# A change to a kernel

A Trainium2 kernel in raw Bass. Each change is traced through the code before it is run; then its result is given, and at the end why.

## The inputs

From the reference program:

~~~python
kernel_name = 'mk_gnn_preln_d1_gnn_r8_870089'
_drawn_inputs = setup_inputs
def setup_inputs(seed: int=0):
    np.random.seed(seed)
    _w = jnp.asarray
    def _rec_inputs():
        import jax
        import jax.numpy as jnp
        _gk = jax.random.key(seed)
        x = -0.000202 + 1 * jax.random.normal(jax.random.fold_in(_gk, 1), (6250, 128), jnp.float32)
        src = jax.random.randint(jax.random.fold_in(_gk, 2), (200000,), 0, 6250, jnp.int32)
        dst = jnp.minimum((6250 * jax.random.uniform(jax.random.fold_in(_gk, 3), (200000,)) ** 2.0).astype(jnp.int32), 49999)
        _o = jnp.argsort(dst, stable=True)
        src = src[_o]
        dst = dst[_o]
        edge_type_30 = jax.random.randint(jax.random.fold_in(_gk, 12), (200000,), 0, 30, jnp.int32)
        return (x, src, dst, edge_type_30)
    x, src, dst, edge_type_30 = _rec_inputs()
    def _L0_gnn_setup():
        import jax, jax.numpy as jnp
        import numpy as np
        N_NODES = 6250
        N_EDGES = 75000
        D_IN = 128
        D_OUT = 128
        NUM_REL = 10
        key = jax.random.key(seed)
        k_x, k_ei, k_et, k_w, k_b = jax.random.split(key, 5)
        x = jax.random.normal(k_x, (N_NODES, D_IN), dtype=jnp.float32)
        edge_index = jax.random.randint(k_ei, (2, N_EDGES), 0, N_NODES, dtype=jnp.int64)
        edge_types = jax.random.randint(k_et, (N_EDGES,), 0, 3 * NUM_REL, dtype=jnp.int64)
        bound = 1.0 / np.sqrt(D_IN)
        W = jax.random.uniform(k_w, (3, D_IN, D_OUT), minval=-bound, maxval=bound, dtype=jnp.float32)
        b = jax.random.uniform(k_b, (3, D_OUT), minval=-bound, maxval=bound, dtype=jnp.float32)
        return {'x': x, 'edge_index': edge_index, 'edge_types': edge_types, 'W': W, 'b': b}
    _L0_gnn_all = _L0_gnn_setup()
    _L0_gnn_in = {k: v for k, v in _L0_gnn_all.items() if k in ('W', 'b')}
    del _L0_gnn_all
    return {'x': x, 'src': src, 'dst': dst, 'edge_type_30': edge_type_30, 'L0_gnn_W': _L0_gnn_in['W'], 'L0_gnn_b': _L0_gnn_in['b']}
def setup_inputs(seed=0):
    import zlib
    import numpy as np
    out = dict(_drawn_inputs(seed))
    spreads = {}
    factors = {'L0_gnn_b': 3.052}
    for name, (base, spread) in spreads.items():
        noise = np.random.default_rng([zlib.crc32(name.encode()), seed]).standard_normal(out[name].shape)
        drawn = base * np.exp(spread * noise) if base else spread * noise
        out[name] = jnp.asarray(drawn.astype(out[name].dtype))
    for name, factor in factors.items():
        out[name] = (out[name] * factor).astype(out[name].dtype)
    return out
~~~

## The kernel

This version passes the check below. Lines that stand in the diff are not repeated here, as marked.

~~~python
from contextlib import ExitStack
import concourse.bass as bass
from concourse import mybir
F32 = mybir.dt.float32
BF16 = mybir.dt.bfloat16
I32 = mybir.dt.int32
ALU = mybir.AluOpType
ACT = mybir.ActivationFunctionType
# ... lines 9 to 15 stand in the diff
def kernel_body(
    nc: bass.Bass,
    x: bass.AP,
    src: bass.AP,
    dst: bass.AP,
    edge_type: bass.AP,
    W: bass.AP,
    b: bass.AP,
    out: bass.AP,
):
    N, D = x.shape
    E = src.shape[0]
    R = W.shape[0]
    RD = R * D
    BLOCKS = -(-N // P)
    NPAD = BLOCKS * P
    LAST_ROWS = N - (BLOCKS - 1) * P
    TILES = -(-E // P)
    LAST_EDGES = E - (TILES - 1) * P
    GROUPS = TILES // GROUP
    TAIL = TILES - GROUPS * GROUP
    assert GROUPS % RING == 0 and 0 < TAIL < GROUP and D == P
    SLABS = -(-TILES // P)
# ... lines 39 to 44 stand in the diff
    assert BLOCKS % XCH == 0
    CH = BLOCKS // XCH
    table = nc.dram_tensor("node_table", (R * NPAD, D), F32, kind="Internal").ap()
    with ExitStack() as ctx:
        def sb(name, shape, dt):
            return ctx.enter_context(nc.sbuf_tensor(name, shape, dt))
        def ps(name, shape, dt=F32):
            return ctx.enter_context(nc.psum_tensor(name, shape, dt))
# ... lines 53 to 64 stand in the diff
        b3 = sb("b3", [3, RD], F32)
        b_rest = sb("b_rest", [3, RD], F32)
        b_part = sb("b_part", [3, 3, RD], BF16)
        b_sum = sb("b_sum", [3, RD], F32)
        b_split = sb("b_split", [3, RD], BF16)
        ones3 = sb("ones3", [3, P], BF16)
        ident = sb("ident", [P, P], F32)
# ... lines 72 to 80 stand in the diff
        dst_col = sb("dst_col", [P, SLABS * P], F32)
        tile_min = sb("tile_min", [P, SLABS], F32)
        tile_max = sb("tile_max", [P, SLABS], F32)
        NG = GROUPS + 1
        edge_ends = sb("edge_ends", [1, 2, NG], F32)
# ... lines 86 to 115 stand in the diff
        centred = sem("centred")
        turned = sem("turned")
        relu_made = sem("relu_made")
        projected = sem("projected")
        y_copied = sem("y_copied")
        y_stored = [sem(f"y_stored{i}") for i in range(YBUF)]
# ... lines 122 to 127 stand in the diff
        sums_zeroed = sem("sums_zeroed")
        gathered = [sem(f"gathered{i}") for i in range(RING)]
        tail_gathered = sem("tail_gathered")
# ... lines 131 to 141 stand in the diff
        x_blocks = x[0:(BLOCKS - 1) * P, :].rearrange("(w p) f -> p w f", p=P)
# ... lines 143 to 167 stand in the diff
                    y_stored[w % YBUF], 16)
            for c in range(CH):
                sp.wait_ge(result_made, c + 1)
                w0, w1 = c * XCH, (c + 1) * XCH
                if c < CH - 1:
                    sp.dma_start(out_blocks[:, w0:w1, :], x_sb[:, w0:w1, :]).then_inc(result_stored, 16)
                else:
                    sp.dma_start(out_blocks[:, w0:w1 - 1, :], x_sb[:, w0:w1 - 1, :]).then_inc(result_stored, 16)
                    sp.dma_start(out[N - LAST_ROWS:N, :], x_sb[0:LAST_ROWS, w1 - 1, :]).then_inc(result_stored, 16)
            sp.wait_ge(result_stored, 16 * (CH + 1))
        @block.gpsimd
        def _(pool):
            pool.memset(x_sb[:, BLOCKS - 1, :], 0.0).then_inc(pads_set, 1)
            for rows in (src_rows, dst_rows, type_rows):
                pool.memset(rows[:, FULL_SLABS, :], 0).then_inc(pads_set, 1)
            pool.memset(ident[:, :], 0.0).then_inc(ident_made, 1)
# ... lines 184 to 200 stand in the diff
            pool.memset(sums[:, :, :], 0.0).then_inc(sums_zeroed, 1)
            def gather(slot, j, rows, landed):
                pool.indirect_dma_start(
                    msg[0:rows, slot, j, 0:D], None, table,
# ... lines 205 to 210 stand in the diff
                    pool.wait_ge(slots_free, r * RING + s + 1)
                    pool.sem_inc(groups_begun, 1)
                    for j in range(GROUP):
                        gather(s, j, P, gathered[s])
            pool.wait_ge(slots_free, GROUPS + 1)
            pool.wait_ge(idx_copied, GROUPS + 1)
            for j in range(TAIL):
                gather(0, j, P if j < TAIL - 1 else LAST_EDGES, tail_gathered)
        @block.scalar
        def _(act):
# ... lines 221 to 239 stand in the diff
                        act.wait_ge(projected, w - 1)
                    act.activation(hT[:, w % 2, :], ps_t[w % 2][:, :], ACT.Relu).then_inc(relu_made, 1)
                if w >= 1:
                    v = w - 1
                    act.wait_ge(projected, v + 1)
# ... lines 245 to 321 stand in the diff
            sum_windows(GROUPS, 0, tail_gathered, 16 * TAIL, TAIL, LAST_EDGES)
        @block.vector
        def _(dve):
            dve.memset(ones3[:, :], 1.0).then_inc(b_steps, 1)
            dve.wait_ge(consts_landed, 64)
            dve.wait_ge(ident_made, 2)
            dve.tensor_copy(b_part[:, 0, :], b3[:, :]).then_inc(b_steps, 1)
            dve.wait_ge(b_steps, 2)
            dve.tensor_tensor(b_rest[:, :], b3[:, :], b_part[:, 0, :], ALU.subtract).then_inc(b_steps, 1)
            dve.wait_ge(b_steps, 3)
            dve.tensor_copy(b_part[:, 1, :], b_rest[:, :]).then_inc(b_steps, 1)
            dve.wait_ge(b_steps, 4)
            dve.tensor_tensor(b_part[:, 2, :], b_rest[:, :], b_part[:, 1, :], ALU.subtract).then_inc(b_steps, 1)
            dve.wait_ge(b_steps, 5)
            dve.tensor_scalar(b_sum[:, :], b_part[:, 0, :], ident[0:3, 0:1], None, ALU.mult).then_inc(b_steps, 1)
            for i in (1, 2):
                dve.wait_ge(b_steps, 5 + i)
                dve.scalar_tensor_tensor(out=b_sum[:, :], in0=b_part[:, i, :], scalar=ident[0:3, i:i + 1],
# ... lines 340 to 437 stand in the diff
    import numpy as _np
    import concourse.bacc as _bacc
    from concourse import mybir as _mybir
    from concourse.bass_utils import run_bass_kernel_spmd as _run
    nc = _bacc.Bacc("TRN2", target_bir_lowering=False, num_devices=1)
    arrays, args = {}, []
    for name in _INS:
        a = _np.ascontiguousarray(inputs[name])
        arrays[f"in_{name}_dram"] = a
        args.append(nc.dram_tensor(f"in_{name}_dram", a.shape, _mybir.dt.from_np(a.dtype), kind="ExternalInput").ap())
    for i, (shape, dtype) in enumerate(_OUTS):
        dt = _mybir.dt.from_np(_np.dtype(dtype))
        args.append(nc.dram_tensor(f"out_{i}_dram", shape, dt, kind="ExternalOutput").ap())
    kernel_body(nc, *args)
    r = _run(nc, [arrays], core_ids=[0])
    got = tuple(r.results[0][f"out_{i}_dram"] for i in range(len(_OUTS)))
    return got[0]
~~~

## The check

Each version is built for the chip and then run in the instruction-level simulator with its race detector on. The run must end, and the outputs must be finite and agree with the reference within bounds. A version can fail by a data race, a semaphore race, a deadlock, NaN or inf, wrong values, a read of memory that it has not written, or a refusal by the build. The simulator fills memory that was never written with NaN and refuses most reads of bytes that still belong to an earlier tile.

## Change 1, to the kernel above

~~~diff
--- before.py
+++ after.py
@@ -9,7 +9,7 @@
 AX_X = mybir.AxisListType.X
 P = 128
 GROUP = 8
-RING = 5
+RING = 3
 REL_EDGE = 10
 EPS = 1e-5
 YBUF = 4
@@ -39,6 +39,9 @@
     FULL_SLABS = TILES // P
     REST_TILES = TILES - FULL_SLABS * P - 1
     DA = D + 1
+    NBUF = 8
+    ROWS_AT, DST_AT = 2, 5
+    DVE_SHARE = 2
     TPP = 4
     XCH = 7
     SLABS_E = -(-SLABS // TPP)
@@ -53,12 +56,12 @@
         def sem(name):
             return ctx.enter_context(nc.semaphore(name))
         x_sb = sb("x_sb", [P, BLOCKS, D], F32)
-        stats = sb("stats", [P, XCH, 6], F32)
+        stats = sb("stats", [P, BLOCKS, 6], F32)
         mv = sb("mv", [P, BLOCKS, 2], F32)
         var_eps = sb("var_eps", [P, BLOCKS], F32)
         std = sb("std", [P, BLOCKS], F32)
         rstd = sb("rstd", [P, BLOCKS], F32)
-        normed = sb("normed", [P, 4, D], F32)
+        normed = sb("normed", [P, NBUF, D], F32)
         hT = sb("hT", [P, 2, P], F32)
         y_sb = sb("y_sb", [P, YBUF, RD], F32)
         w_sb = sb("w_sb", [P, R, D], F32)
@@ -72,9 +75,8 @@
         src_rows = sb("src_rows", [P, SLABS, P], I32)
         dst_rows = sb("dst_rows", [P, SLABS, P], I32)
         type_rows = sb("type_rows", [P, SLABS, P], I32)
-        row_rows = sb("row_rows", [P, SLABS, P], I32)
-        rowf_rows = sb("rowf_rows", [P, SLABS, P], F32)
-        shift_rows = sb("shift_rows", [P, SLABS, P], I32)
+        rel_rows = sb("rel_rows", [P, SLABS, P], F32)
+        row_rows = sb("row_rows", [P, SLABS, P], F32)
         dstf_rows = sb("dstf_rows", [P, SLABS, P], F32)
         row_idx = sb("row_idx", [P, SLABS * P], I32)
         idx_ring = sb("idx_ring", [P, RING, GROUP], I32)
@@ -86,30 +88,36 @@
         ends_int = sb("ends_int", [1, 2, NG], I32)
         win_ends = sb("win_ends", [1, 2, NG], I32)
         win_count = sb("win_count", [1, NG], F32)
-        win_upto = sb("win_upto", [1, NG], F32)
+        extras = sb("extras", [1, NG], F32)
+        extras_upto = sb("extras_upto", [1, NG], F32)
         zeros1 = sb("zeros1", [1, NG], F32)
         plan = sb("plan", [1, NG, 3], I32)
         iota = sb("iota", [P, NPAD], F32)
-        onehot = sb("onehot", [P, GROUP, P], F32)
+        onehot = sb("onehot", [P, RING, GROUP, P], F32)
+        onehot_x = sb("onehot_x", [P, GROUP, P], F32)
         msg = sb("msg", [P, RING, GROUP, DA], F32)
         sums = sb("sums", [P, BLOCKS, DA], F32)
         deg = sb("deg", [P, BLOCKS], F32)
         rdeg = sb("rdeg", [P, BLOCKS], F32)
-        mean = sb("mean", [P, XCH, D], F32)
         ps_t = [ps(f"ps_t{i}", [P, P]) for i in range(2)]
         ps_y = [ps(f"ps_y{i}", [P, RD]) for i in range(2)]
         ps_e = [ps(f"ps_e{i}", [P, TPP * P]) for i in range(2)]
-        ps_sum = ps("ps_sum", [P, DA])
+        ps_first = [bank[:, 0:DA] for bank in (ps_y[0], ps_y[1], ps_e[0])]
+        ps_x = ps("ps_x", [P, DA])
         x_landed = [sem(f"x_landed{c}") for c in range(CH)]
         pads_set = sem("pads_set")
-        edges_landed = sem("edges_landed")
+        rows_landed = sem("rows_landed")
+        dst_landed = sem("dst_landed")
         consts_landed = sem("consts_landed")
         ident_made = sem("ident_made")
         iota_made = sem("iota_made")
         rows_made = sem("rows_made")
+        rows_turned = sem("rows_turned")
+        rows_copied = sem("rows_copied")
         b_steps = sem("b_steps")
         ends_made = sem("ends_made")
         stats_made = sem("stats_made")
+        mv_made = sem("mv_made")
         var_made = sem("var_made")
         std_made = sem("std_made")
         rstd_made = sem("rstd_made")
@@ -122,6 +130,7 @@
         edges_turned = sem("edges_turned")
         edges_copied = sem("edges_copied")
         ends_turned = sem("ends_turned")
+        ends_reduced = sem("ends_reduced")
         plan_steps = sem("plan_steps")
         plan_made = sem("plan_made")
         ones_set = sem("ones_set")
@@ -131,11 +140,15 @@
         groups_begun = sem("groups_begun")
         idx_copied = sem("idx_copied")
         slots_free = sem("slots_free")
+        first_added = sem("first_added")
+        extra_added = sem("extra_added")
         onehot_made = sem("onehot_made")
-        window_summed = sem("window_summed")
-        window_added = sem("window_added")
+        first_summed = sem("first_summed")
+        extra_made = sem("extra_made")
+        extra_summed = sem("extra_summed")
         rdeg_made = sem("rdeg_made")
         mean_made = sem("mean_made")
+        mean_scaled = sem("mean_scaled")
         result_made = sem("result_made")
         result_stored = sem("result_stored")
         block = ctx.enter_context(nc.Block())
@@ -143,25 +156,33 @@
         out_blocks = out[0:(BLOCKS - 1) * P, :].rearrange("(w p) f -> p w f", p=P)
         table_rows = table.rearrange("(g w p) f -> w p g f", g=R, p=P)
         PADS = 4
-        def edge_loads(eng, sb_rows, dram, twice):
+        def edge_loads(eng, sb_rows, dram, twice, landed):
             eng.dma_start(sb_rows[:, 0:FULL_SLABS, :],
-                          dram[0:FULL_SLABS * P * P].rearrange("(s p e) -> p s e", p=P, e=P)).then_inc(edges_landed, 16)
+                          dram[0:FULL_SLABS * P * P].rearrange("(s p e) -> p s e", p=P, e=P)).then_inc(landed, 16)
             rest = FULL_SLABS * P * P
             eng.dma_start(sb_rows[0:REST_TILES, FULL_SLABS, :],
-                          dram[rest:rest + REST_TILES * P].rearrange("(p e) -> p e", e=P)).then_inc(edges_landed, 16)
+                          dram[rest:rest + REST_TILES * P].rearrange("(p e) -> p e", e=P)).then_inc(landed, 16)
             last = dram[E - LAST_EDGES:E].rearrange("(a e) -> a e", a=1)
-            eng.dma_start(sb_rows[REST_TILES:REST_TILES + 1, FULL_SLABS, 0:LAST_EDGES], last).then_inc(edges_landed, 16)
+            eng.dma_start(sb_rows[REST_TILES:REST_TILES + 1, FULL_SLABS, 0:LAST_EDGES], last).then_inc(landed, 16)
             if twice:
                 eng.dma_start(sb_rows[REST_TILES:REST_TILES + 1, FULL_SLABS, LAST_EDGES:2 * LAST_EDGES],
-                              last).then_inc(edges_landed, 16)
+                              last).then_inc(landed, 16)
         assert 2 * LAST_EDGES == P
-        EDGE_DMAS = 10
         @block.sync
         def _(sp):
             sp.wait_ge(pads_set, PADS)
-            edge_loads(sp, dst_rows, dst, True)
-            edge_loads(sp, src_rows, src, False)
-            edge_loads(sp, type_rows, edge_type, False)
+            for c in range(CH):
+                w0, w1 = c * XCH, (c + 1) * XCH
+                if c < CH - 1:
+                    sp.dma_start(x_sb[:, w0:w1, :], x_blocks[:, w0:w1, :]).then_inc(x_landed[c], 16)
+                else:
+                    sp.dma_start(x_sb[:, w0:w1 - 1, :], x_blocks[:, w0:w1 - 1, :]).then_inc(x_landed[c], 16)
+                    sp.dma_start(x_sb[0:LAST_ROWS, w1 - 1, :], x[N - LAST_ROWS:N, :]).then_inc(x_landed[c], 16)
+                if c == 1:
+                    edge_loads(sp, type_rows, edge_type, False, rows_landed)
+                    edge_loads(sp, src_rows, src, False, rows_landed)
+                if c == 3:
+                    edge_loads(sp, dst_rows, dst, True, dst_landed)
             for w in range(BLOCKS):
                 sp.wait_ge(y_copied, w + 1)
                 sp.dma_start(table_rows[w], y_sb[:, w % YBUF, :].rearrange("p (g f) -> p g f", g=R)).then_inc(
@@ -184,17 +205,6 @@
             pool.wait_ge(ident_made, 1)
             pool.affine_select(out=ident[:, :], in_=ident[:, :], compare_op=ALU.not_equal, fill=1.0,
                                base=0, pattern=[[-1, P]], channel_multiplier=1).then_inc(ident_made, 1)
-            pool.wait_ge(edges_landed, 16 * EDGE_DMAS)
-            pool.tensor_scalar(row_rows[:, :, :], type_rows[:, :, :], float(REL_EDGE), float(NPAD),
-                               ALU.is_ge, ALU.mult).then_inc(rows_made, 1)
-            pool.tensor_scalar(shift_rows[:, :, :], type_rows[:, :, :], float(2 * REL_EDGE), float(NPAD),
-                               ALU.is_ge, ALU.mult).then_inc(rows_made, 1)
-            pool.wait_ge(rows_made, 2)
-            pool.tensor_tensor(row_rows[:, :, :], row_rows[:, :, :], shift_rows[:, :, :], ALU.add).then_inc(rows_made, 1)
-            pool.wait_ge(rows_made, 3)
-            pool.tensor_tensor(row_rows[:, :, :], row_rows[:, :, :], src_rows[:, :, :], ALU.add).then_inc(rows_made, 1)
-            pool.wait_ge(rows_made, 4)
-            pool.tensor_copy(rowf_rows[:, :, :], row_rows[:, :, :]).then_inc(rows_made, 1)
             pool.iota(iota[:, :], [[1, NPAD]], base=0, channel_multiplier=0,
                       allow_small_or_imprecise_dtypes=True).then_inc(iota_made, 1)
             pool.memset(msg[:, :, :, D:DA], 1.0).then_inc(ones_set, 1)
@@ -205,6 +215,7 @@
                     bass.IndirectOffsetOnAxis(ap=idx_ring[0:rows, slot, j:j + 1], axis=0)).then_inc(landed, 16)
             for i in range(YBUF):
                 pool.wait_ge(y_stored[i], 16 * len(range(i, BLOCKS, YBUF)))
+            pool.sem_inc(slots_free, RING)
             with pool.Fori(0, GROUPS // RING) as r:
                 for s in range(RING):
                     pool.wait_ge(idx_copied, r * RING + s + 1)
@@ -221,19 +232,12 @@
             act.dma_start(w_sb[:, :, :], W.rearrange("g k f -> k g f")).then_inc(consts_landed, 16)
             for i in range(3):
                 act.dma_start(b3[i:i + 1, :], b.rearrange("(a g) f -> a (g f)", a=1)).then_inc(consts_landed, 16)
-            act.wait_ge(pads_set, 1)
-            for c in range(CH):
-                w0, w1 = c * XCH, (c + 1) * XCH
-                if c < CH - 1:
-                    act.dma_start(x_sb[:, w0:w1, :], x_blocks[:, w0:w1, :]).then_inc(x_landed[c], 16)
-                else:
-                    act.dma_start(x_sb[:, w0:w1 - 1, :], x_blocks[:, w0:w1 - 1, :]).then_inc(x_landed[c], 16)
-                    act.dma_start(x_sb[0:LAST_ROWS, w1 - 1, :], x[N - LAST_ROWS:N, :]).then_inc(x_landed[c], 16)
             for w in range(BLOCKS + 1):
                 if w < BLOCKS and w % XCH == 0:
-                    c = w // XCH
-                    act.wait_ge(var_made, c + 1)
-                    act.activation(std[:, w:w + XCH], var_eps[:, w:w + XCH], ACT.Sqrt).then_inc(std_made, 1)
+                    for c in ([0, 1] if w == 0 else [w // XCH + 1] if w // XCH + 1 < CH else []):
+                        act.wait_ge(var_made, c + 1)
+                        act.activation(std[:, c * XCH:(c + 1) * XCH], var_eps[:, c * XCH:(c + 1) * XCH],
+                                       ACT.Sqrt).then_inc(std_made, 1)
                 if w < BLOCKS:
                     act.wait_ge(turned, w + 1)
                     if w >= 2:
@@ -245,77 +249,86 @@
                     if v >= YBUF:
                         act.wait_ge(y_stored[v % YBUF], 16 * (v // YBUF))
                     act.activation(y_sb[:, v % YBUF, :], ps_y[v % 2][:, :], ACT.Copy).then_inc(y_copied, 1)
-            act.wait_ge(edges_copied, 2 * SLABS_E)
+            act.wait_ge(rows_copied, SLABS_E)
             with act.Fori(0, GROUPS // RING) as r:
                 for s in range(RING):
-                    act.wait_ge(gathered[s], r * (16 * GROUP))
+                    act.wait_ge(slots_free, r * RING + s + 1)
                     act.activation(idx_ring[:, s, :], row_idx[:, bass.ds((r * RING + s) * GROUP, GROUP)],
                                    ACT.Copy).then_inc(idx_copied, 1)
-            act.wait_ge(gathered[0], GROUPS // RING * (16 * GROUP))
+            act.wait_ge(slots_free, GROUPS + 1)
             act.activation(idx_ring[:, 0, 0:TAIL], row_idx[:, GROUPS * GROUP:TILES], ACT.Copy).then_inc(idx_copied, 1)
             act.wait_ge(rdeg_made, 2)
-            for w in range(BLOCKS):
-                if w >= XCH:
-                    act.wait_ge(result_made, w // XCH)
-                act.activation(mean[:, w % XCH, :], sums[:, w, 0:D], ACT.Relu,
-                               scale=rdeg[:, w:w + 1]).then_inc(mean_made, 1)
+            for c in range(CH):
+                for w in range(c * XCH + DVE_SHARE, (c + 1) * XCH):
+                    last = act.activation(sums[:, w, 0:D], sums[:, w, 0:D], ACT.Relu, scale=rdeg[:, w:w + 1])
+                last.then_inc(mean_made, 1)
         @block.tensor
         def _(pe):
             pe.wait_ge(ident_made, 2)
-            def turn_edges(k, rows):
-                if k >= 2:
-                    pe.wait_ge(edges_copied, k - 1)
-                k0 = (k % SLABS_E) * TPP
-                n = min(TPP, SLABS - k0)
-                for i in range(n):
-                    last = pe.transpose(ps_e[k % 2][:, i * P:(i + 1) * P], rows[:, k0 + i, :], ident[:, :])
-                last.then_inc(edges_turned, 1)
-            pe.wait_ge(ends_made, 1)
-            for k in range(SLABS_E):
-                turn_edges(k, dstf_rows)
-            pe.wait_ge(rows_made, 5)
-            for k in range(SLABS_E, 2 * SLABS_E):
-                turn_edges(k, rowf_rows)
-            pe.wait_ge(ends_made, 3)
-            n = 2 * SLABS_E
-            for m, ends in enumerate((tile_min, tile_max)):
+            def turn(rows, turned_sem, copied_sem):
                 for k in range(SLABS_E):
-                    pe.wait_ge(edges_copied, n - 1)
-                    k0 = k * TPP
-                    for i in range(min(TPP, SLABS - k0)):
-                        last = pe.matmul(ps_e[n % 2][0:1, i * P:(i + 1) * P], ends[:, k0 + i:k0 + i + 1],
-                                         ident[:, :], start=True, stop=True)
-                    last.then_inc(edges_turned, 1)
-                    n += 1
+                    if k >= 2:
+                        pe.wait_ge(copied_sem, k - 1)
+                    for i in range(min(TPP, SLABS - k * TPP)):
+                        last = pe.transpose(ps_e[k % 2][:, i * P:(i + 1) * P], rows[:, k * TPP + i, :], ident[:, :])
+                    last.then_inc(turned_sem, 1)
+            def turn_ends():
+                for m, ends in enumerate((tile_min, tile_max)):
+                    for k in range(SLABS_E):
+                        n = m * SLABS_E + k
+                        if n < 2:
+                            pe.wait_ge(edges_copied, SLABS_E)
+                        else:
+                            pe.wait_ge(ends_reduced, n - 1)
+                        for i in range(min(TPP, SLABS - k * TPP)):
+                            last = pe.matmul(ps_e[n % 2][0:1, i * P:(i + 1) * P],
+                                             ends[:, k * TPP + i:k * TPP + i + 1], ident[:, :], start=True, stop=True)
+                        last.then_inc(ends_turned, 1)
             pe.wait_ge(consts_landed, 64)
-            pe.wait_ge(b_steps, 9)
             for w in range(BLOCKS + 1):
                 if w < BLOCKS:
                     pe.wait_ge(centred, w + 1)
                     if w >= 2:
                         pe.wait_ge(relu_made, w - 1)
-                    pe.transpose(ps_t[w % 2][:, :], normed[:, w % 4, :], ident[:, :]).then_inc(turned, 1)
+                    pe.transpose(ps_t[w % 2][:, :], normed[:, w % NBUF, :], ident[:, :]).then_inc(turned, 1)
                 if w >= 1:
                     v = w - 1
+                    if v == 0:
+                        pe.wait_ge(b_steps, 9)
                     if v >= 2:
                         pe.wait_ge(y_copied, v - 1)
                     pe.matmul(ps_y[v % 2][:, :], ones3[:, :], b_split[:, :], start=True, stop=False)
                     pe.wait_ge(relu_made, v + 1)
                     pe.matmul(ps_y[v % 2][:, :], hT[:, v % 2, :], w_sb[:, :, :].rearrange("k g f -> k (g f)"),
                               start=False, stop=True).then_inc(projected, 1)
+                if w == ROWS_AT * XCH:
+                    pe.wait_ge(rows_made, 3)
+                    turn(row_rows, rows_turned, rows_copied)
+                if w == DST_AT * XCH:
+                    pe.wait_ge(rows_copied, SLABS_E)
+                    pe.wait_ge(ends_made, 1)
+                    turn(dstf_rows, edges_turned, edges_copied)
+            pe.wait_ge(ends_made, 3)
+            turn_ends()
+            def sum_tiles(to, onehots, slot, tiles, last_rows):
+                for j in range(tiles):
+                    rows = P if j < tiles - 1 else last_rows
+                    last = pe.matmul(to, onehots[0:rows, j, :], msg[0:rows, slot, j, :],
+                                     start=(j == 0), stop=(j == tiles - 1))
+                return last
             def sum_windows(g, slot, landed, level, tiles, last_rows):
+                pe.wait_ge(onehot_made, g + 1)
+                pe.wait_ge(landed, level)
+                sum_tiles(ps_first[slot], onehot[:, slot, :, :], slot, tiles, last_rows).then_inc(first_summed, 1)
                 count = pe.value_load(plan[0:1, bass.ds(g, 1), 1:2], min_val=1, max_val=BLOCKS)
-                before = pe.value_load(plan[0:1, bass.ds(g, 1), 2:3], min_val=0, max_val=NG * BLOCKS)
-                with pe.Fori(0, count) as i:
-                    pe.wait_ge(onehot_made, before + i + 1)
-                    pe.wait_ge(landed, level)
-                    for j in range(tiles):
-                        rows = P if j < tiles - 1 else last_rows
-                        last = pe.matmul(ps_sum[:, :], onehot[0:rows, j, :], msg[0:rows, slot, j, :],
-                                         start=(j == 0), stop=(j == tiles - 1))
-                    last.then_inc(window_summed, 1)
+                with pe.If(count > 1):
+                    before = pe.value_load(plan[0:1, bass.ds(g, 1), 2:3], min_val=0, max_val=NG * BLOCKS)
+                    with pe.Fori(1, count) as i:
+                        pe.wait_ge(extra_made, before + i)
+                        sum_tiles(ps_x[:, :], onehot_x, slot, tiles, last_rows).then_inc(extra_summed, 1)
             pe.wait_ge(plan_made, 1)
             pe.wait_ge(ones_set, 1)
+            pe.wait_ge(y_copied, BLOCKS)
             with pe.Fori(0, GROUPS // RING) as r:
                 for s in range(RING):
                     sum_windows(r * RING + s, s, gathered[s], (r + 1) * (16 * GROUP), GROUP, P)
@@ -340,98 +353,139 @@
                                          in1=b_sum[:, :], op0=ALU.mult, op1=ALU.add).then_inc(b_steps, 1)
             dve.wait_ge(b_steps, 8)
             dve.tensor_copy(b_split[:, :], b_sum[:, :]).then_inc(b_steps, 1)
-            dve.wait_ge(edges_landed, 16 * EDGE_DMAS)
-            dve.tensor_copy(dstf_rows[:, :, :], dst_rows[:, :, :]).then_inc(ends_made, 1)
-            dve.wait_ge(ends_made, 1)
-            dve.tensor_reduce(tile_min[:, :], dstf_rows[:, :, :], AX_X, ALU.min).then_inc(ends_made, 1)
-            dve.tensor_reduce(tile_max[:, :], dstf_rows[:, :, :], AX_X, ALU.max).then_inc(ends_made, 1)
-            for k in range(2 * SLABS_E):
-                to = dst_col if k < SLABS_E else row_idx
-                k0 = (k % SLABS_E) * TPP * P
-                n = min(TPP * P, SLABS * P - k0)
-                dve.wait_ge(edges_turned, k + 1)
-                dve.tensor_copy(to[:, k0:k0 + n], ps_e[k % 2][:, 0:n]).then_inc(edges_copied, 1)
-            k = 2 * SLABS_E
+            def norm_stats(c):
+                w0, w1 = c * XCH, (c + 1) * XCH
+                dve.wait_ge(x_landed[c], 16 if c < CH - 1 else 32)
+                for w in range(w0, w1):
+                    dve.bn_stats(stats[:, w, :], x_sb[:, w, :]).then_inc(stats_made, 1)
+                dve.wait_ge(stats_made, w1)
+                for w in range(w0, w1):
+                    dve.bn_aggr(mv[:, w, :], stats[:, w, :]).then_inc(mv_made, 1)
+                dve.wait_ge(mv_made, w1)
+                dve.tensor_scalar(var_eps[:, w0:w1], mv[:, w0:w1, 1], EPS, None, ALU.add).then_inc(var_made, 1)
+            def norm(c):
+                w0, w1 = c * XCH, (c + 1) * XCH
+                dve.wait_ge(std_made, c + 1)
+                dve.reciprocal(rstd[:, w0:w1], std[:, w0:w1]).then_inc(rstd_made, 1)
+                dve.wait_ge(rstd_made, c + 1)
+                for w in range(w0, w1):
+                    if w >= NBUF:
+                        dve.wait_ge(turned, w - NBUF + 1)
+                    dve.tensor_scalar(normed[:, w % NBUF, :], x_sb[:, w, :], mv[:, w, 0:1], rstd[:, w:w + 1],
+                                      ALU.subtract, ALU.mult).then_inc(centred, 1)
+            def edge_rows():
+                dve.wait_ge(rows_landed, 16 * 6)
+                dve.tensor_scalar(rel_rows[:, :, :], type_rows[:, :, :], float(2 * REL_EDGE), None,
+                                  ALU.is_ge).then_inc(rows_made, 1)
+                dve.wait_ge(rows_made, 1)
+                dve.scalar_tensor_tensor(out=rel_rows[:, :, :], in0=type_rows[:, :, :], scalar=float(REL_EDGE),
+                                         in1=rel_rows[:, :, :], op0=ALU.is_ge, op1=ALU.add).then_inc(rows_made, 1)
+                dve.wait_ge(rows_made, 2)
+                dve.scalar_tensor_tensor(out=row_rows[:, :, :], in0=rel_rows[:, :, :], scalar=float(NPAD),
+                                         in1=src_rows[:, :, :], op0=ALU.mult, op1=ALU.add).then_inc(rows_made, 1)
+            def copy_turned(to, turned_sem, copied_sem):
+                for k in range(SLABS_E):
+                    k0 = k * TPP * P
+                    n = min(TPP * P, SLABS * P - k0)
+                    dve.wait_ge(turned_sem, k + 1)
+                    dve.tensor_copy(to[:, k0:k0 + n], ps_e[k % 2][:, 0:n]).then_inc(copied_sem, 1)
+            def tile_ends():
+                dve.wait_ge(dst_landed, 16 * 4)
+                dve.tensor_copy(dstf_rows[:, :, :], dst_rows[:, :, :]).then_inc(ends_made, 1)
+                dve.wait_ge(ends_made, 1)
+                dve.tensor_reduce(tile_min[:, :], dstf_rows[:, :, :], AX_X, ALU.min).then_inc(ends_made, 1)
+                dve.tensor_reduce(tile_max[:, :], dstf_rows[:, :, :], AX_X, ALU.max).then_inc(ends_made, 1)
+            norm_stats(0)
+            for c in range(CH):
+                if c + 1 < CH:
+                    norm_stats(c + 1)
+                norm(c)
+                if c == ROWS_AT - 1:
+                    edge_rows()
+                if c == ROWS_AT:
+                    copy_turned(row_idx, rows_turned, rows_copied)
+                if c == DST_AT - 1:
+                    tile_ends()
+                if c == DST_AT:
+                    copy_turned(dst_col, edges_turned, edges_copied)
             for m, op in enumerate((ALU.min, ALU.max)):
-                for kk in range(SLABS_E):
-                    t0 = kk * TPP * P
+                for k in range(SLABS_E):
+                    n = m * SLABS_E + k
+                    t0 = k * TPP * P
                     tiles = min(TPP * P, GROUPS * GROUP - t0)
-                    dve.wait_ge(edges_turned, k + 1)
+                    dve.wait_ge(ends_turned, n + 1)
                     last = dve.tensor_reduce(edge_ends[:, m, t0 // GROUP:(t0 + tiles) // GROUP],
-                                             ps_e[k % 2][0:1, 0:tiles].rearrange("a (g j) -> a g j", j=GROUP), AX_X, op)
-                    if kk == SLABS_E - 1:
+                                             ps_e[n % 2][0:1, 0:tiles].rearrange("a (g j) -> a g j", j=GROUP), AX_X, op)
+                    if k == SLABS_E - 1:
                         last = dve.tensor_reduce(edge_ends[:, m, GROUPS:NG],
-                                                 ps_e[k % 2][0:1, tiles:tiles + TAIL], AX_X, op)
-                    last.then_inc(edges_copied, 1)
-                    k += 1
+                                                 ps_e[n % 2][0:1, tiles:tiles + TAIL], AX_X, op)
+                    last.then_inc(ends_reduced, 1)
             def step(ins):
                 plan_count[0] += 1
                 ins.then_inc(plan_steps, 1)
                 dve.wait_ge(plan_steps, plan_count[0])
             plan_count = [0]
-            dve.wait_ge(edges_copied, k)
+            dve.wait_ge(ends_reduced, 2 * SLABS_E)
             step(dve.tensor_scalar(ends_int[:, :, :], edge_ends[:, :, :], 0.0, float(N - 1), ALU.max, ALU.min))
-            step(dve.tensor_scalar(win_ends[:, :, :], ends_int[:, :, :], P.bit_length() - 1, None, ALU.logical_shift_right))
-            step(dve.tensor_tensor(win_count[:, :], win_ends[:, 1, :], win_ends[:, 0, :], ALU.subtract))
-            step(dve.tensor_scalar(win_count[:, :], win_count[:, :], 1.0, None, ALU.add))
+            step(dve.tensor_scalar(win_ends[:, :, :], ends_int[:, :, :], P.bit_length() - 1, None,
+                                   ALU.logical_shift_right))
+            step(dve.tensor_tensor(extras[:, :], win_ends[:, 1, :], win_ends[:, 0, :], ALU.subtract))
             step(dve.memset(zeros1[:, :], 0.0))
-            step(dve.tensor_tensor_scan(win_upto[:, :], win_count[:, :], zeros1[:, :], 0.0, ALU.add, ALU.add))
-            step(dve.tensor_tensor(win_upto[:, :], win_upto[:, :], win_count[:, :], ALU.subtract))
+            step(dve.tensor_tensor_scan(extras_upto[:, :], extras[:, :], zeros1[:, :], 0.0, ALU.add, ALU.add))
             step(dve.tensor_copy(plan[:, :, 0], win_ends[:, 0, :]))
-            step(dve.tensor_copy(plan[:, :, 1], win_count[:, :]))
-            dve.tensor_copy(plan[:, :, 2], win_upto[:, :]).then_inc(plan_made, 1)
-            for c in range(CH):
-                w0, w1 = c * XCH, (c + 1) * XCH
-                dve.wait_ge(x_landed[c], 16 if c < CH - 1 else 32)
-                if c >= 1:
-                    dve.wait_ge(stats_made, c * 2 * XCH)
-                for w in range(w0, w1):
-                    dve.bn_stats(stats[:, w - w0, :], x_sb[:, w, :]).then_inc(stats_made, 1)
-                for w in range(w0, w1):
-                    dve.wait_ge(stats_made, c * 2 * XCH + XCH + 0)
-                    dve.bn_aggr(mv[:, w, :], stats[:, w - w0, :]).then_inc(stats_made, 1)
-                dve.wait_ge(stats_made, (c + 1) * 2 * XCH)
-                dve.tensor_scalar(var_eps[:, w0:w1], mv[:, w0:w1, 1], EPS, None, ALU.add).then_inc(var_made, 1)
-                dve.wait_ge(std_made, c + 1)
-                dve.reciprocal(rstd[:, w0:w1], std[:, w0:w1]).then_inc(rstd_made, 1)
-                dve.wait_ge(rstd_made, c + 1)
-                for w in range(w0, w1):
-                    if w >= 4:
-                        dve.wait_ge(turned, w - 3)
-                    dve.tensor_scalar(normed[:, w % 4, :], x_sb[:, w, :], mv[:, w, 0:1], rstd[:, w:w + 1],
-                                      ALU.subtract, ALU.mult).then_inc(centred, 1)
-            def add_windows(g, tiles):
-                first = dve.value_load(plan[0:1, bass.ds(g, 1), 0:1], min_val=0, max_val=BLOCKS - 1)
+            step(dve.tensor_scalar(plan[:, :, 1], extras[:, :], 1.0, None, ALU.add))
+            step(dve.tensor_tensor(plan[:, :, 2], extras_upto[:, :], extras[:, :], ALU.subtract))
+            dve.sem_inc(plan_made, 1)
+            def load_first(g):
+                return dve.value_load(plan[0:1, bass.ds(g, 1), 0:1], min_val=0, max_val=BLOCKS - 1)
+            def one_hots(to, g, w, made):
+                dve.tensor_tensor(
+                    to, dst_col[:, bass.ds(g * GROUP, GROUP)].unsqueeze(2).to_broadcast([P, GROUP, P]),
+                    iota[:, bass.ds(w * P, P)].unsqueeze(1).to_broadcast([P, GROUP, P]),
+                    ALU.is_equal).then_inc(made, 1)
+            def add(bank, w, added):
+                where = sums[:, bass.ds(w, 1), :].rearrange("p a f -> p (a f)")
+                dve.tensor_tensor(where, where, bank, ALU.add).then_inc(added, 1)
+            def add_windows(g, slot):
+                first = load_first(g)
                 count = dve.value_load(plan[0:1, bass.ds(g, 1), 1:2], min_val=1, max_val=BLOCKS)
-                before = dve.value_load(plan[0:1, bass.ds(g, 1), 2:3], min_val=0, max_val=NG * BLOCKS)
-                with dve.Fori(0, count) as i:
-                    w = nc.s_assert_within(first + i, 0, BLOCKS - 1, skip_runtime_bounds_check_because=
-                                           "the plan's windows end at the last one: the dst behind it are clamped")
-                    dve.tensor_tensor(
-                        onehot[:, 0:tiles, :],
-                        dst_col[:, bass.ds(g * GROUP, tiles)].unsqueeze(2).to_broadcast([P, tiles, P]),
-                        iota[:, bass.ds(w * P, P)].unsqueeze(1).to_broadcast([P, tiles, P]),
-                        ALU.is_equal).then_inc(onehot_made, 1)
-                    dve.wait_ge(window_summed, before + i + 1)
-                    where = sums[:, bass.ds(w, 1), :].rearrange("p a f -> p (a f)")
-                    dve.tensor_tensor(where, where, ps_sum[:, :], ALU.add).then_inc(window_added, 1)
-                    dve.wait_ge(window_added, before + i + 1)
-            dve.wait_ge(plan_made, 1)
+                dve.wait_ge(first_summed, g + 1)
+                add(ps_first[slot], first, first_added)
+                with dve.If(count > 1):
+                    before = dve.value_load(plan[0:1, bass.ds(g, 1), 2:3], min_val=0, max_val=NG * BLOCKS)
+                    with dve.Fori(1, count) as i:
+                        w = nc.s_assert_within(first + i, 0, BLOCKS - 1, skip_runtime_bounds_check_because=
+                                               "the plan's windows end at the last one: the dst behind it are clamped")
+                        one_hots(onehot_x[:, :, :], g, w, extra_made)
+                        dve.wait_ge(extra_summed, before + i)
+                        dve.wait_ge(first_added, g + 1)
+                        add(ps_x[:, :], w, extra_added)
+                        dve.wait_ge(extra_added, before + i)
             dve.wait_ge(iota_made, 1)
             dve.wait_ge(sums_zeroed, 1)
-            dve.sem_inc(slots_free, RING)
+            one_hots(onehot[:, 0, :, :], 0, load_first(0), onehot_made)
             with dve.Fori(0, GROUPS // RING) as r:
                 for s in range(RING):
-                    add_windows(r * RING + s, GROUP)
+                    nxt = (s + 1) % RING
+                    one_hots(onehot[:, nxt, :, :], r * RING + s + 1, load_first(r * RING + s + 1), onehot_made)
+                    add_windows(r * RING + s, s)
+                    dve.wait_ge(first_added, r * RING + s + 1)
                     dve.sem_inc(slots_free, 1)
-            add_windows(GROUPS, TAIL)
+            add_windows(GROUPS, 0)
+            dve.wait_ge(first_added, NG)
             dve.tensor_scalar(deg[:, :], sums[:, :, D], 1.0, None, ALU.max).then_inc(rdeg_made, 1)
             dve.wait_ge(rdeg_made, 1)
             dve.reciprocal(rdeg[:, :], deg[:, :]).then_inc(rdeg_made, 1)
+            dve.wait_ge(rdeg_made, 2)
             for c in range(CH):
-                dve.wait_ge(mean_made, (c + 1) * XCH)
-                dve.tensor_tensor(x_sb[:, c * XCH:(c + 1) * XCH, :], mean[:, :, :],
-                                  x_sb[:, c * XCH:(c + 1) * XCH, :], ALU.add).then_inc(result_made, 1)
+                w0, w1 = c * XCH, (c + 1) * XCH
+                for w in range(w0, w0 + DVE_SHARE):
+                    dve.tensor_scalar(sums[:, w, 0:D], sums[:, w, 0:D], rdeg[:, w:w + 1], 0.0,
+                                      ALU.mult, ALU.max).then_inc(mean_scaled, 1)
+                dve.wait_ge(mean_scaled, (c + 1) * DVE_SHARE)
+                dve.wait_ge(mean_made, c + 1)
+                dve.tensor_tensor(x_sb[:, w0:w1, :], sums[:, w0:w1, 0:D],
+                                  x_sb[:, w0:w1, :], ALU.add).then_inc(result_made, 1)
 _INS = ['x', 'src', 'dst', 'edge_type_30', 'L0_gnn_W', 'L0_gnn_b']
 _OUTS = [((6250, 128), 'float32')]
 def kernel(**inputs):
~~~

### Trace

1. The diff in order.
- `RING` 5 to 3. New `NBUF=8`, `ROWS_AT=2`, `DST_AT=5`, `DVE_SHARE=2`.
- SBUF: `stats` per block, `normed` 8 deep, `rel_rows`/`row_rows` in F32, `extras`, `extras_upto`, `onehot` per slot, `onehot_x`; `mean` is gone.
- PSUM: `ps_first` aliases `ps_y[0]`, `ps_y[1]`, `ps_e[0]`; `ps_x` takes the place of `ps_sum`.
- Semaphores are split: `rows_landed`, `dst_landed`, `rows_turned`, `rows_copied`, `ends_reduced`, `first_*`, `extra_*`, `mean_scaled`.
- sync: x loads and edge loads interleaved. gpsimd: row arithmetic removed, `sem_inc(slots_free, RING)` added.
- scalar: square roots one chunk ahead, index copies gated by `slots_free`, in-place mean.
- tensor: turns inside the block loop, first window unrolled, extras under `If`.
- vector: reordered pre-stage, one-hots one group ahead, new plan, shared final scaling.

2. Constants. N=6250 gives BLOCKS=49, NPAD=6272, CH=7. E=200000 gives TILES=1563, LAST_EDGES=64, GROUPS=195, TAIL=3, SLABS=13, SLABS_E=4, REST_TILES=26. `GROUPS % RING`: 195 = 3*65, so the assert holds. The tail uses slot 0, and 195 % 3 = 0.

3. Space. The large terms per partition are x_sb 25088, iota 25088, sums 25284, six row arrays 39936, row_idx and dst_col 13312, onehot 12288, onehot_x 4096, msg 12384, and y_sb 6144. With the rest the total is about 192000 bytes, against roughly 208 KiB usable. It fits. PSUM has as many tensors of the same shapes as before. `ps_y` (1536 bytes each) and `ps_e` (2048 bytes each) cannot share a bank with one another, so the three `ps_first` views lie in three banks, and `ps_x` cannot join a full `ps_e` bank.

4. Loads. The first x load waits for `pads_set` 4, which covers the memset of block 48 and the three slab-12 memsets. type and src are 3 DMAs each, and `rows_landed` is waited at 96. dst is 4 DMAs, waited at 64. x chunk 6 is waited at 32. Each wait is for the full total, so partial completions cannot meet it.

5. Statistics. `stats_made` and `mv_made` each rise by 7 per chunk, and the waits are `w1` = 7, 14, ..., 49. The per-block `stats` removes the slot reuse. For `normed` slot w%8, w=8 waits `turned` 1, w=20 waits 13 and w=48 waits 41; each is exactly the transpose of block w-8.

6. Can the new interleaving lock up?
- ACT at w=0 does roots 0 and 1, needing `var_made` 2; DVE runs `norm_stats(0)` and `(1)` before `norm(0)`.
- ACT at w=7 needs `var_made` 3, produced at c=1 before `norm(1)`. At w=35 it does chunk 6, and at w=42 the list is empty.
- PE at w=14 has issued transpose 14 (`turned` 15), then waits `rows_made` 3. DVE runs `edge_rows` after `norm(1)`, whose highest need is `turned` 6, and `centred` 15 comes later from `norm(2)`, so rows_made is already reached.
- PE turn k=2 waits `rows_copied` 1. DVE arrives there after `norm(2)`, which needs `turned` 13 and `std_made` 3, both available.
- At w=35 PE has `turned` 36 and waits `rows_copied` 4 and `ends_made` 1. `norm(5)` needs `turned` 34 at most, then `copy_turned(dst_col, ...)` serves the turn.

No cycle appears.

7. Row values. `rel_rows` = (type>=20), then (type>=10)+rel, giving 0, 1 or 2; then rel*6272+src, at most 18815, exact in fp32. Each in-chain read has its `rows_made` wait. Padding is zeroed, so the transposes read written memory.

8. `ps_e` sharing. In each turn, k writes bank k%2 after k-1 copies. The dst turn begins after `rows_copied` 4. `turn_ends` waits `edges_copied` 4 for n<2, then `ends_reduced` n-1: n=2 waits 1, n=7 waits 6. DVE reads n after `ends_turned` n+1. In each half, at k=3, t0=1536, tiles=24, edge_ends[192:195] is filled, then [24:27] goes to entry 195.

9. Is `dst_col` read by DVE without a wait for DVE's own write? The Trainium skill warns (VectorE page) that the drain does not make a same-engine read-after-write safe. No direct `edges_copied` wait stands in the vector stream. However, PE waits `edges_copied` 4 before raising `ends_turned`, and DVE waits `ends_turned`; the order is carried through PE.

10. Plan. `extras` = last-first window; the scan minus `extras` is the exclusive sum; count = extras+1. Every step increments and waits `plan_steps`, so `dve.sem_inc(plan_made, 1)`, a sequencer action, follows finished writes. `win_count` is left unused. DVE's own loads of `plan` come after those waits.

11. `slots_free` has two incrementers. Pool adds 3 after all `y_stored` waits. DVE's first +1 needs `first_summed` 1, hence `gathered[0]`=128, hence Pool's gathers, which follow its own increment. Levels 1 to 3 are met only by Pool and levels from 4 only by DVE. The total is 198, and the tail wait of 196 is met by group 192's release, the last slot-0 user. No semaphore race.

12. `idx_ring` reuse. For g=3, ACT waits `slots_free` 4, which DVE raises after PE consumed `gathered[0]`, so the gather has read its offsets. A middle group, 97 (slot 1), waits 98 = 3+95, the release of group 94. The last, 194, waits 195, the release of group 191. The same gate protects `gathered[s]` from overlapping rounds. Its value ends at 65*128=8320.

13. One-hot slots. At iteration g, DVE writes group g+1 into slot (g+1)%3, last read by group g-2. DVE has already waited `first_summed` g in iteration g-1. At g=194 it makes group 195: `dst_col` 1560:1568 lies within 1664 columns, all written. PE waits `onehot_made` g+1; the final count is 196.

14. `ps_first` reuse. PE group g+3 waits `onehot_made` g+4, issued by DVE in iteration g+2, after `first_added` g+2. Group g's read is therefore over. The first uses: `pe.wait_ge(y_copied, BLOCKS)` frees both `ps_y` banks from ACT, and `plan_made` follows `ends_reduced` 8 for `ps_e[0]`. While PE fills the next slot, DVE reads another bank.

15. Extras. For i=1, DVE raises `extra_made` to before+1, PE waits that level, sums into `ps_x`, and DVE waits `extra_summed` before+1, adds, and waits `extra_added`. The next `onehot_x` write and the next `ps_x` write come after that. The release of the msg slot follows all extras. Both engines branch on the same plan cell, so the counts agree.

16. `sums` chain. Each group ends with `first_added` g+1 waited, and extras are waited in their loop, so the next read-modify-write sees landed data. The tail ends with `first_added` 196.

17. Finish. `deg` is waited at `rdeg_made` 1 and `rdeg` at 2 on both engines. DVE scales w0 and w0+1, ACT the other five: 7 per chunk, disjoint. Only ACT's fifth activation raises `mean_made`; the Trainium skill describes ScalarE's queue as strict FIFO, so its completion covers the earlier four. DVE's own two are waited by `mean_scaled` 2(c+1). The multiply with max 0 equals Relu with scale. The final add reads sums columns 0:128 only.

18. Operands. `add` takes one PSUM input. `scalar_tensor_tensor` mixes F32 and I32 inputs; the b chain already mixes dtypes in this instruction with BF16 and F32, and the VectorE page has integers converted to fp32. GpSimd gets no PSUM operand.

19. Weighing. No fault was found. The riskiest new access is PE overwriting the aliased `ps_first` banks, closed by `pe.wait_ge(y_copied, BLOCKS)` and by `dve.wait_ge(first_added, r * RING + s + 1)` ahead of later one-hots. What remains is builder behaviour around engine-level `If` and the larger semaphore values. The forecast is a pass.

Verdict before the run: it passes the check (chance of passing: 87 in 100).

### Result

The version passed the check.

## Why change 1 passed

A near version failed with a data race:

~~~text
RaceCondition: Single-core race (core 0)
READ(sums) without proper synchronization with prior op WRITE(sums) which is DVE instruction #205, but this READ is only synchronized with DVE instructions through #204.
Prior Instruction I-1768 : DVE TensorTensor out=[dt.float32@sums_set:R[DVE_tmp_1773][[6321, 128], [1, 129]]] in=[dt.float32@sums_set:R[DVE_tmp_1773][[6321, 128], [1, 129]], dt.float32@ps_y0_set:[[384, 128], [1, 129]]] op=AluOpType.add  update:S[sums_added]++1
[cut]
~~~

From that version to this one:

~~~diff
--- before.py
+++ after.py
@@ -141,5 +141,6 @@
         idx_copied = sem("idx_copied")
         slots_free = sem("slots_free")
-        sums_added = sem("sums_added")
+        first_added = sem("first_added")
+        extra_added = sem("extra_added")
         onehot_made = sem("onehot_made")
         first_summed = sem("first_summed")
@@ -443,12 +444,12 @@
                     iota[:, bass.ds(w * P, P)].unsqueeze(1).to_broadcast([P, GROUP, P]),
                     ALU.is_equal).then_inc(made, 1)
-            def add(bank, w):
+            def add(bank, w, added):
                 where = sums[:, bass.ds(w, 1), :].rearrange("p a f -> p (a f)")
-                dve.tensor_tensor(where, where, bank, ALU.add).then_inc(sums_added, 1)
+                dve.tensor_tensor(where, where, bank, ALU.add).then_inc(added, 1)
             def add_windows(g, slot):
                 first = load_first(g)
                 count = dve.value_load(plan[0:1, bass.ds(g, 1), 1:2], min_val=1, max_val=BLOCKS)
                 dve.wait_ge(first_summed, g + 1)
-                add(ps_first[slot], first)
+                add(ps_first[slot], first, first_added)
                 with dve.If(count > 1):
                     before = dve.value_load(plan[0:1, bass.ds(g, 1), 2:3], min_val=0, max_val=NG * BLOCKS)
@@ -458,5 +459,7 @@
                         one_hots(onehot_x[:, :, :], g, w, extra_made)
                         dve.wait_ge(extra_summed, before + i)
-                        add(ps_x[:, :], w)
+                        dve.wait_ge(first_added, g + 1)
+                        add(ps_x[:, :], w, extra_added)
+                        dve.wait_ge(extra_added, before + i)
             dve.wait_ge(iota_made, 1)
             dve.wait_ge(sums_zeroed, 1)
@@ -467,6 +470,8 @@
                     one_hots(onehot[:, nxt, :, :], r * RING + s + 1, load_first(r * RING + s + 1), onehot_made)
                     add_windows(r * RING + s, s)
+                    dve.wait_ge(first_added, r * RING + s + 1)
                     dve.sem_inc(slots_free, 1)
             add_windows(GROUPS, 0)
+            dve.wait_ge(first_added, NG)
             dve.tensor_scalar(deg[:, :], sums[:, :, D], 1.0, None, ALU.max).then_inc(rdeg_made, 1)
             dve.wait_ge(rdeg_made, 1)
~~~

Every group adds its sums into `sums` by a read-modify-write at a register-held window, and the next group often adds to the same window. Both accesses are on the vector engine, so queue order alone must not be trusted. The VectorE page says the drain does not make a same-engine read-after-write safe, and the message applies the same demand.

The near version incremented `sums_added`, but none of its printed lines waited on it. Its message names an add of `ps_y0` into `sums` at a register address as the unordered write. That operand is slot 0's `ps_first`, so the write is a first-window add of a slot-0 group or of the tail. The later reader is not printed. It is likely the next group's add.

This version splits the counter so that each level is known. `dve.wait_ge(first_added, g + 1)` precedes each extra's add and `dve.wait_ge(extra_added, before + i)` follows it. `dve.wait_ge(first_added, r * RING + s + 1)` closes each group, and `dve.wait_ge(first_added, NG)` stands before `deg`. A single counter would have needed a level that mixes `g` with `before`. On a chip the near version was not run: the page found one intervening vector operation enough to remove the stale read, but the tail's add can be followed directly by the `deg` read.

The trace in hindsight. The forecast was right. Step 16 decided it: it closes the `sums` chain with `first_added` g+1, the waits in the extras loop and 196 at the tail. It does not cite the `first_added` wait ahead of each extra's add, and step 19 ranks the aliased PSUM banks above this chain, though the near version broke on `sums`. The pass settles for the simulator the doubts step 19 left, on the engine-level `If` and the semaphore levels such as 8320; it settles neither for a chip.

To carry over. When one engine repeatedly reads and rewrites an accumulator at register-held addresses, check that every add and the final reader comes behind a wait or an explicit drain that covers the preceding add, including across a conditional branch and at the tail; an increment that nothing waits on orders nothing.
